# A change to a kernel

A Trainium2 kernel in raw Bass. Each change is traced through the code before it is run; then its result is given, and at the end why.

## The inputs

The reference program's inputs, by name, type and shape:

~~~text
x: float32 [16, 64, 128]
ctx_1024: float32 [16, 64, 128]
mask_BxS2_ik0: int32 [16, 64]
L0_xattn_w_q: float32 [128, 128]
L0_xattn_w_kv: float32 [128, 256]
L0_xattn_w_proj: float32 [128, 128]
L0_xattn_b_proj: float32 [128]
L0_xattn_g_x: float32 [128]
L0_xattn_b_x: float32 [128]
L0_xattn_g_kv: float32 [128]
L0_xattn_b_kv: float32 [128]
L0_ffn_Wq: float32 [16, 128, 64]
L0_ffn_Wk: float32 [16, 128, 64]
L0_ffn_Wv: float32 [16, 8, 128, 64]
L0_ffn_Wo: float32 [16, 8, 64, 128]
L0_ffn_Wsel_v: float32 [16, 8, 128]
L0_ffn_Wsel_o: float32 [16, 8, 128]
L0_ffn_ln1_g: float32 [128]
L0_ffn_ln1_b: float32 [128]
L0_ffn_ln2_g: float32 [128]
L0_ffn_ln2_b: float32 [128]
L0_ffn_W1: float32 [128, 512]
L0_ffn_b1: float32 [512]
L0_ffn_W2: float32 [512, 128]
L0_ffn_b2: float32 [128]
~~~

## The kernel

This version passes the check below. Parts that the changes do not touch are left out, as marked.

~~~python
from contextlib import ExitStack
import numpy as np
import concourse.bass as bass
from concourse import mybir
F32 = mybir.dt.float32
F32R = mybir.dt.float32r
BF16 = mybir.dt.bfloat16
I32 = mybir.dt.int32
ALU = mybir.AluOpType
ACT = mybir.ActivationFunctionType
AX_X = mybir.AxisListType.X
P = 128
BATCH, SEQ, DIM = 16, 64, 128
TILES = BATCH * SEQ // P
# ... lines 15 to 30 left out
C_ALL = C_ROWS + 3 * DIM
# ... lines 32 to 58 left out
class Count:
    def __init__(self, sem, per, first=0):
        self.sem, self.per, self.first = sem, per, first
    def at(self, i, k=None):
        return i * self.per + (self.per if k is None else k) + self.first
# ... lines 64 to 69 left out
        before = 0 if n == QUARTERS - 1 else n * self.per
# ... lines 71 to 75 left out
def layout(inputs, const):
# ... lines 77 to 85 left out
    out = {
# ... lines 87 to 93 left out
        "params": np.concatenate([const, cols] + rows, 1),
    }
    return {n: np.ascontiguousarray(t) for n, t in out.items()}
def build(nc, x, ctx_in, mask, w_x, Wq, Wk, Wv, Wo, Wsel, W1, W2, const_params, const_sel, const_fill, const_idb,
          out):
    st = ExitStack()
    with st:
        def sb(name, shape, dt=F32):
            return st.enter_context(nc.sbuf_tensor(name, shape, dt))
        def sem(name, per=1, first=0):
            return Count(st.enter_context(nc.semaphore(name)), per, first)
# ... lines 105 to 107 left out
        params = sb("params", [P, C_ALL])
        cst = params[:, 0:C_END]
# ... lines 110 to 115 left out
        masked = sb("masked", [P, TILES, P], BF16)
# ... lines 117 to 121 left out
        cols = params[:, C_COLS:C_COLS + 16]
# ... lines 123 to 125 left out
        rows = params[:, C_ROWS:C_ROWS + 3 * DIM].rearrange("p (a d) -> p a d", a=3)
# ... lines 127 to 161 left out
        srcT_lo = sb("srcT_lo", [P, 2, P], F32R)
        sg = sb("sg", [P, 2 * H, E])
        lg_e = sb("lg_e", [P, 2 * H, E])
        top = sb("top", [P, 2, 2 * H])
        eq = sb("eq", [P, 2 * H, E])
        oh1 = sb("oh1", [P, 2 * H, E])
        oh2 = sb("oh2", [P, 2 * H, E])
        l2 = lg_e
        kk = sb("kk", [P, 2 * H])
        gate = sb("gate", [P, 2, 2, H, E])
        go3 = sb("go3", [P, QUADS, 4, 4, E], BF16)
        go_n = sb("go_n", [P, H, E])
        q_T = sb("q_T", [P, HP, P])
        f_mx = sb("f_mx", [P, H])
        att = sb("att", [P, H, SEQ])
        v = sb("v", [P, H, HD])
        f_sum = sb("f_sum", [P, H])
        gy = sb("gy", [P, 4, E, HD])
        f_rc = sb("f_rc", [P, H])
        tail_bn = sb("tail_bn", [P, 2, QUARTERS, QT, 6])
        tail_mv = sb("tail_mv", [P, 2, QUARTERS, QT, 2])
        tail_ve = sb("tail_ve", [P, 2, QUARTERS, 2, QT])
        with ExitStack() as phase_1:
            def sb_1(name, shape, dt=F32):
                return phase_1.enter_context(nc.sbuf_tensor(name, shape, dt))
            wv_hi = sb_1("wv_hi", [P, H, E * HD], F32R)
            wv_lo = sb_1("wv_lo", [P, H, E * HD], F32R)
            qk = sb_1("qk", [P, 2 * H, HD])
            kT = sb_1("kT", [P, HP, P])
            p_f = sb_1("p_f", [P, H, SEQ])
        with ExitStack() as arrival:
            big_w = arrival.enter_context(nc.sbuf_tensor("big_w", [P, H, E * HD], F32))
        wo_lo = sb("wo_lo", [P, H, E * HD], F32R)
        wo_hi = sb("wo_hi", [P, H, E * HD], F32R)
        g_hi = sb("g_hi", [P, 4, HTOK], F32R)
        g_lo = sb("g_lo", [P, 4, HTOK], F32R)
        rot_s = kT[:].rearrange("p k t -> p (k t)").rearrange("p (h n) -> p h n", n=NROT)
        rot_ck = p_f[:, 0:8, :].rearrange("p h s -> p (h s)").rearrange("p (h n) -> p h n", n=NROT)
        gy_flat = gy[:].rearrange("p k e n -> p (k e n)")
        mask_k = gy_flat[:, 0:TILES * P].bitcast(I32).rearrange("p (t s) -> p t s", t=TILES)
        sel = late_w[:, 0:8, :].rearrange("p h s -> p (h s)").bitcast(BF16).rearrange("p (a m) -> p a m", m=P)
        W1_sb = late_w[:, 8:12, :].rearrange("p h s -> p (h s)")
        W2_sb = late_w[:, 12:16, :]
        ps = st.enter_context(nc.psum_tensor("ps", [P, 8, 512], F32))
        Y = [ps[:, 0, :], ps[:, 1, :]]
        A = ps[:, 2:4, :].rearrange("p a b -> p (a b)")
        T = ps[:, 4:6, :].rearrange("p a b -> p (a b)")
        X = ps[:, 6:8, :].rearrange("p a b -> p (a b)")
        X0, X1 = ps[:, 6, :], ps[:, 7, :]
        room = Room(hat=x_hat, nT=x_nT, kT=x_kT, v=x_v, qd=x_qd, p=x_p, mx=x_mx, att=x_att, rc=x_rc,
                    o=x_o, oT=x_oT, X=X, X0=X0, X1=X1)
        spare = qk[:].rearrange("p h n -> p (h n)")
        beside_room = Room(
            hat=spare[:, 0:2 * P].rearrange("p (a d) -> p a d", a=2),
            nT=spare[:, 2 * P:4 * P].rearrange("p (a d) -> p a d", a=2),
            kT=spare[:, 4 * P:5 * P], oT=kT[:, 0, :], o=kT[:, 1, :].rearrange("p (h d) -> p h d", d=XD),
            qd=spare[:, 8 * P:12 * P].rearrange("p (b a h s) -> p b a h s", b=2, a=2, h=2),
            v=v[:, :, HD - XD - 1:HD], p=p_f, mx=f_mx, att=att, rc=f_rc,
            X=ps[:, 0:2, :].rearrange("p a b -> p (a b)"), X0=ps[:, 0, :], X1=ps[:, 1, :])
        def x_o_bank(r, h):
            return (r.X0, r.X1)[h // 8]
        go_quads = go_n[:].rearrange("p (q h) e -> p q h e", q=QUADS)
        def go_part(k):
            return go3[:, :, :, k, :]
        def proj(half):
            return (T, A)[half].rearrange("p (h n) -> p h n", h=H)
        def sum_bank(a):
            return ps[:, 2 + a, 0:HP]
        def last_sum_bank(a):
            return ps[:, 3 + a, 0:HP]
        def oT_banks(i):
            return ps[:, 3:5, :] if i == TILES - 1 else ps[:, 4:6, :]
        def gt_bank(i):
            return ps[:, 3 if i == TILES - 1 else 4, 0:2 * P].bitcast(BF16)
        def at_room(j):
            return beside_room if isinstance(j, int) and j == 1 else room
        loads = {n: sem("ld_" + n) for n in
                 ["sel", "x", "ctx", "mask", "vec", "xw", "qk", "wsel", "ff", "idb"]}
        ld_wv = [sem(f"ld_wv{k}") for k in range(H // 2)]
        ld_wo = [sem(f"ld_wo{k}") for k in range(HP)]
# ... lines 242 to 247 stand in the diff
        xs_mx, xs_e, xs_pt = sem("xs_mx"), sem("xs_e"), sem("xs_pt")
        xs_att, xs_pv, xs_rc, xs_o = sem("xs_att"), sem("xs_pv"), sem("xs_rc"), sem("xs_o")
        xs_ot, xs_otc, xs_pj, xs_x2 = sem("xs_ot"), sem("xs_otc"), sem("xs_pj"), sem("xs_x2")
        xs_b, xs_keep = sem("xs_b"), sem("xs_keep")
        fs_bn, fs_mv, fs_r, fs_src = sem("fs_bn"), sem("fs_mv"), sem("fs_r", 4), sem("fs_src")
        g_tp, g_srcT, g_g, g_lg, g_top = sem("g_tp"), sem("g_srcT"), sem("g_g"), sem("g_lg"), sem("g_top", 11)
        g_one, g_sig, g_gate = sem("g_one"), sem("g_sig"), sem("g_gate", 2)
        f_srcT, f_gate, f_q, f_k, f_qkev = sem("f_srcT"), sem("f_gate"), sem("f_q"), sem("f_k"), sem("f_qkev", 2)
        f_low = sem("f_low")
        f_go, f_gt, f_got, f_rot = sem("f_go", 5), sem("f_gt"), sem("f_got"), sem("f_rot", 4)
        f_raq, f_rak = sem("f_raq", 2), sem("f_rak", 2)
        f_qt, f_kt, f_qb, f_kb = sem("f_qt"), sem("f_kt"), sem("f_qb"), sem("f_kb")
        f_s, f_m, f_e = sem("f_s"), sem("f_m"), sem("f_e")
        f_pt, f_att, f_pv, f_rcs = sem("f_pt"), sem("f_att"), sem("f_pv"), sem("f_rcs")
        f_add, f_sm, f_otev, f_pvh = sem("f_add"), sem("f_sm"), sem("f_otev"), sem("f_pvh", 2)
        f_y, f_vg, f_es = sem("f_y", H), sem("f_vg", H), sem("f_es", 3 * H // 2)
        f_esd = sem("f_esd")
        SUM_ON_DVE = (2, 7)
        ON_POOL = [pair for pair in range(HP) if pair not in SUM_ON_DVE]
        STEPS = HP * E
        DIRECT = 3
        ORDER = ((0, 3, 4, 1, 5, 6, 2, 7), (3, 0, 4, 5, 1, 6, 7, 2))
        PER_PAIR = E - DIRECT
        SPLIT_STEPS = HP * PER_PAIR
        LATE = 2
        VEC_LOADS, FF_LOADS = 2, 2
        p_bc, p_gm, p_main = sem("p_bc", STEPS), sem("p_gm", STEPS), sem("p_main", STEPS)
        wo_rounded, wo_split, p_hi = sem("wo_rounded"), sem("wo_split"), sem("p_hi", SPLIT_STEPS)
        p_lo, p_low = sem("p_lo", SPLIT_STEPS), sem("p_low", SPLIT_STEPS)
        WO_PIECES = H // 2
        TAIL_SHIFT = 27
        AHEAD = 4
        MID = (DIRECT + E + 1) // 2
        PE_AT = (3, 4, 8, 27, 34)
        DVE_AT = (3, 14, 18, 22)
        ACT_AT = (6, 16, 20, 30)
        ROUND_AT = (9, 16, 26, 34)
        LOW_AT = (5, 8, 10, 12, 24, 26, 28, 31, 36, 38, 42, 44)
        BIAS_AT = (50, 52)
        def early_tails(s, at, tail):
            for n in range(2):
                for k, t in at:
                    if s - TAIL_SHIFT * n == t:
                        tail(n, k)
        def late_tails(steps, tail):
            for k in range(steps):
                tail(QUARTERS - 2, k)
                tail(QUARTERS - 1, k)
        def step(s):
            quad, j = s // (2 * E), s % (2 * E)
            return quad, j % 2, ORDER[j % 2][j // 2]
        def direct(s):
            return step(s)[2] < DIRECT
        def splits(s):
            return sum(not direct(t) for t in range(s + 1))
        t_acc, t_rt, t_bn, t_mv = [quarter_sem(*a) for a in (("t_acc",), ("t_rt",), ("t_bn", QT), ("t_mv", QT))]
        t_half = quarter_sem("t_half")
        t_r, t_z, t_zt, t_y1 = [quarter_sem(*a) for a in (("t_r", 2), ("t_z", QT), ("t_zt",), ("t_y1",))]
        t_h, t_relu, t_o = [quarter_sem(*a) for a in (("t_h", 4), ("t_relu", 4), ("t_o",))]
        t_z2, t_z2t, u_bn = [quarter_sem(*a) for a in (("t_z2",), ("t_z2t",), ("u_bn", QT))]
        u_mv, u_r, u_g = [quarter_sem(*a) for a in (("u_mv", QT), ("u_r", 2), ("u_g", QT))]
        u_out, u_st, u_x2 = quarter_sem("u_out", QT), quarter_sem("u_st", 16), sem("u_x2")
        block = st.enter_context(nc.Block())
        def first(i):
            return isinstance(i, int) and i == 0
        out_tok = out.rearrange("(t b) s d -> (b s) t d", b=2)
        wo_part = [w[:, :, :].rearrange("p (a b) n -> p a (b n)", b=2).rearrange("p a (e n) -> p a e n", e=E)
                   for w in (wo_hi, wo_lo)]
        g_ring = [x_att[:, 8 * k:8 * k + 8, :].rearrange("p h s -> p (h s)") for k in range(RING - 4)]
        g_ring += [gy[:, k, :, :].rearrange("p e n -> p (e n)") for k in range(4)]
        wo_now = big_w[:, :, :].rearrange("p (a b) n -> p a (b n)", b=2).rearrange("p a (e n) -> p a e n", e=E)
        LAST_SPLIT = max(s for s in range(STEPS) if not direct(s))
        acc = [(ps[:, 6, :], ps[:, 7, :]), (ps[:, 3, :], ps[:, 4, :])]
        BC = [ps[:, 2, :], ps[:, 0, :], ps[:, 1, :], ps[:, 5, :]]
        def tail_banks(n):
            a, h0, h1 = (0, 1, 5) if n == QUARTERS - 1 else (6, 7, 2) if n == QUARTERS - 2 else (6, 7, 7)
            return ps[:, a, 0:QTOK], [ps[:, h0, 0:QTOK], ps[:, h1, 0:QTOK]]
        def columns(n):
            return slice(n % 2 * QTOK, (n % 2 + 1) * QTOK)
        att_flat, qT_flat = att[:, :, :].rearrange("p h s -> p (h s)"), q_T[:].rearrange("p k s -> p (k s)")
# ... lines 328 to 333 left out
        def _(sp):
            sp.dma_start(x_all[:], x).then_inc(loads["x"].sem, 16)
            sp.dma_start(c_all[:], ctx_in).then_inc(loads["ctx"].sem, 16)
            sp.dma_start(params[:], const_params).then_inc(loads["vec"].sem, 16)
# ... lines 338 to 361 left out
        def _(pe):
# ... lines 363 to 374 left out
            def x_scores(j, half):
                r = at_room(j)
                def fill(c):
                    return pe.matmul(r.X[:, 512 * c:512 * c + 512], fill_row[:],
                                     masked[:, j, :].unsqueeze(1).broadcast_to([P, 4, P]), start=True,
                                     stop=False, skip_group_check=True)
                def eight_heads(g0, g1):
                    for k in range(4):
                        pair, b = k // 2, k % 2
                        for g in (g0, g1):
                            at = SEQ * (2 * (2 * g + pair) + b)
                            mm = pe.matmul(r.X[:, at:at + SEQ],
                                           r.qd[32 * g:32 * g + 32, b, pair].rearrange("p h s -> p (h s)"),
                                           r.kT[32 * g:32 * g + 32, SEQ * b:SEQ * b + SEQ], start=False,
                                           stop=(g % 2 == 1 and k == 3), skip_group_check=True)
                    return mm
                if half == 0:
                    pe.wait_ge(xs_qk.sem, xs_qk.at(j))
                    if j >= 2:
                        pe.wait_ge(g_lg.sem, g_lg.at(j - 1))
                    fill(0)
                    fill(1)
                    eight_heads(0, 2).then_inc(xs_sa.sem, 1)
                else:
                    pe.wait_ge(xs_sa.sem, xs_sa.at(j))
                    eight_heads(1, 3).then_inc(xs_s.sem, 1)
            def x_ptrans(j):
                r = at_room(j)
                pe.wait_ge(xs_e.sem, xs_e.at(j))
                for k in range(8):
                    mm = pe.transpose(r.X[:, P * k:P * k + P], r.p[:, 2 * k:2 * k + 2, :].rearrange(
                        "p h s -> p (h s)"), ident)
                mm.then_inc(xs_pt.sem, 1)
            def x_values(j, half):
                r = at_room(j)
                if half == 0:
                    pe.wait_ge(xs_att.sem, xs_att.at(j))
                for k in range(XH // 2 * half, XH // 2 * (half + 1)):
                    for b in range(2):
                        h = (k + XH // 2 * b) % XH
                        rows = slice(SEQ * b, SEQ * b + SEQ)
                        mm = pe.matmul(x_o_bank(r, h)[rows, (XD + 1) * (h % 8):(XD + 1) * (h % 8 + 1)],
                                       r.att[rows, h, :], r.v[rows, h, :], start=True, stop=True)
                if half == 1:
                    mm.then_inc(xs_pv.sem, 1)
            def x_otrans(j):
                r = at_room(j)
                pe.wait_ge(xs_o.sem, xs_o.at(j))
                pe.transpose(r.X1[:, 0:P], r.o[:, :, :].rearrange("p h d -> p (h d)"), ident).then_inc(xs_ot.sem, 1)
            def x_out(j):
                r = at_room(j)
                pe.wait_ge(xs_otc.sem, xs_otc.at(j))
                pe.matmul(r.X1[:, P:2 * P], r.oT[:], wproj_sb, start=True, stop=True).then_inc(xs_pj.sem, 1)
            def g_transpose(g):
                pe.wait_ge(fs_src.sem, fs_src.at(g))
                pe.transpose(X1[:, 3 * P:4 * P], src_all[:, g, :], ident).then_inc(g_tp.sem, 1)
            def g_logits(g):
                pe.wait_ge(g_srcT.sem, g_srcT.at(g))
                pe.matmul(X1[:, P:3 * P], srcT[:, g % 2], wsel_sb[:], start=True, stop=True).then_inc(g_g.sem, 1)
            def f_project(i, half):
                w, dst, done = ((Wq_sb, T, f_q), (Wk_sb, A, f_k))[half]
                pe.wait_ge(g_srcT.sem, g_srcT.at(i))
                if i > 0 and half == 0:
                    pe.wait_ge(f_att.sem, f_att.at(i, 0))
                if i > 0 and half == 1:
                    pe.wait_ge(f_e.sem, f_e.at(i, 0))
                for c in range(2):
                    mm = pe.matmul(dst[:, 512 * c:512 * c + 512], srcT[:, i % 2],
                                   w[:, 8 * c:8 * c + 8, :].rearrange("p h s -> p (h s)"), start=True, stop=True)
                mm.then_inc(done.sem, 1)
            def residual(hf):
                if hf == 0:
                    pe.wait_ge(xs_x2.sem, xs_x2.at(TILES - 1))
                for t in range(HT):
                    pe.matmul(acc[hf][0][:, P * t:P * t + P], src_all[:, HT * hf + t, :], ident, start=(t == 0),
                              stop=False, skip_group_check=True)
            def f_value(i, h):
                if h < 2 and not first(i):
                    pe.wait_ge(f_vg.sem, f_vg.at(i, h - 1))
                if h >= 2:
                    pe.wait_ge(f_vg.sem, f_vg.at(i, h - 1))
                if h == 0:
# ... lines 457 to 464 stand in the diff
                pe.matmul(Y[h % 2], lo, wv_hi[:, h, :], start=False, stop=True).then_inc(f_y.sem, 1)
            def f_turn(i, half, dst, done):
                added = (f_raq, f_rak)[half]
                pe.wait_ge(added.sem, added.at(i))
                for k in range(8):
                    mm = pe.transpose(dst[:, P * k:P * k + P],
                                      qk[:, H * half + 2 * k:H * half + 2 * k + 2, :].rearrange(
                                          "p h s -> p (h s)"), ident)
                mm.then_inc(done.sem, 1)
            def f_qtrans(i):
                if not first(i):
                    pe.wait_ge(f_rcs.sem, f_rcs.at(i, 0))
                f_turn(i, 0, A, f_qt)
            def f_ktrans(i):
                if not first(i):
                    pe.wait_ge(f_otev.sem, f_otev.at(i, 0))
                f_turn(i, 1, T, f_kt)
            def f_scores(i, half):
                if half == 0:
                    pe.wait_ge(f_qb.sem, f_qb.at(i))
                    pe.wait_ge(f_kb.sem, f_kb.at(i))
                for n in range(HP * half, HP * (half + 1)):
                    for a in range(2):
                        k, b = (n + HP * a) % H // 2, n % 2
                        rows, at = slice(HD * a, HD * a + HD), SEQ * (2 * k + b)
                        mm = pe.matmul(A[rows, at:at + SEQ], q_T[rows, k, SEQ * b:SEQ * b + SEQ],
                                       kT[rows, k, SEQ * b:SEQ * b + SEQ], start=True, stop=True)
                if half == 1:
                    mm.then_inc(f_s.sem, 1)
            def f_ptrans(i):
                pe.wait_ge(f_e.sem, f_e.at(i))
                if i > 0:
                    pe.wait_ge(f_got.sem, f_got.at(i - 1))
                for k in range(8):
                    mm = pe.transpose(T[:, P * k:P * k + P], p_f[:, 2 * k:2 * k + 2, :].rearrange(
                        "p h s -> p (h s)"), ident)
                mm.then_inc(f_pt.sem, 1)
            def d_gtrans(i):
                pe.wait_ge(f_go.sem, f_go.at(i))
                if i < TILES - 1:
                    pe.wait_ge(f_kb.sem, f_kb.at(i + 1))
                if i == TILES - 1:
                    pe.wait_ge(f_otev.sem, f_otev.at(i))
                for q in range(QUADS):
                    mm = pe.transpose(gt_bank(i)[:, P * q:P * q + P], go3[:, q].rearrange("p h s e -> p (h s e)"),
                                      identb[:])
                mm.then_inc(f_gt.sem, 1)
            def d_values(i, half):
                if half == 0:
                    pe.wait_ge(f_att.sem, f_att.at(i))
                    if i == TILES - 1:
                        pe.wait_ge(f_es.sem, f_es.at(i, 3 * len(ON_POOL)))
                        pe.wait_ge(f_esd.sem, len(SUM_ON_DVE))
                    else:
                        pe.wait_ge(f_es.sem, f_es.at(i))
                    if not (isinstance(i, int) and i == TILES - 1):
                        pe.wait_ge(f_raq.sem, f_raq.at(i + 1))
                for bank in range(2):
                    if half == 1:
                        pe.wait_ge(f_pvh.sem, f_pvh.at(i, bank + 1))
                    for k in range(4 * bank, 4 * bank + 4):
                        for b in range(2):
                            a, rows = (b + half) % 2, slice(SEQ * b, SEQ * b + SEQ)
                            at = P * (k % 4) + SEQ * b
                            mm = pe.matmul(oT_banks(i)[HD * a:HD * a + HD, bank, at:at + SEQ],
                                           v[rows, 2 * k + a, :], att[rows, 2 * k + a, :], start=True, stop=True)
                    if half == 0:
                        mm.then_inc(f_pvh.sem, 1)
                if half == 1:
                    mm.then_inc(f_pv.sem, 1)
            def d_sums(i):
                pe.wait_ge(f_add.sem, f_add.at(i))
                if i == TILES - 1:
                    pe.wait_ge(f_otev.sem, f_otev.at(i))
                if not (isinstance(i, int) and i == TILES - 1):
                    pe.wait_ge(f_rot.sem, f_rot.at(i + 1))
                by_batch = f_sum[:, :].rearrange("p (k b) -> p b k", b=2)
                for a in range(2):
                    own = slice(HD * a, HD * a + HD)
                    for b in range(2):
                        bank = last_sum_bank(a) if i == TILES - 1 else sum_bank(a)
                        mm = pe.matmul(bank[SEQ * b:SEQ * b + SEQ, :], ident[own, own], by_batch[own, b, :],
                                       start=True, stop=True)
                mm.then_inc(f_sm.sem, 1)
            def tile(i, d, g, x):
                f_value(i, 0)
                f_value(i, 1)
                if i > 0:
                    f_project(i, 0)
                    f_project(i, 1)
                if x is not None:
                    x_transpose(x)
                f_value(i, 2)
                f_value(i, 3)
                if x is not None:
                    x_project(x)
                if g is not None:
                    g_transpose(g)
                if d is not None:
                    d_values(d, 0)
                    d_values(d, 1)
                    d_sums(d)
                if g is not None:
                    g_logits(g)
                f_value(i, 4)
                f_value(i, 5)
                if x is not None:
                    x_scores(x, 0)
                    x_scores(x, 1)
                f_qtrans(i)
                f_value(i, 6)
                f_value(i, 7)
                f_ktrans(i)
                f_value(i, 8)
                f_value(i, 9)
                f_scores(i, 0)
                f_scores(i, 1)
                f_value(i, 10)
                f_value(i, 11)
                if d is not None:
                    d_gtrans(d)
                if x is not None:
                    x_ptrans(x)
                f_value(i, 12)
                f_value(i, 13)
                if x is not None:
                    x_values(x, 0)
                    x_values(x, 1)
                f_value(i, 14)
                if x is not None:
                    x_otrans(x)
                f_value(i, 15)
                if i == TILES - 1:
                    residual(0)
# ... lines 599 to 604 stand in the diff
            x_transpose(1)
            x_project(0)
            x_project(1)
# ... lines 608 to 620 stand in the diff
            pe.wait_ge(loads["qk"].sem, 32)
            f_project(0, 0)
# ... lines 623 to 630 stand in the diff
                tile(i, i - 1, i + 1, i + 2)
            tile(TILES - 2, TILES - 3, TILES - 1, None)
            tile(TILES - 1, TILES - 2, None, None)
            def spread_two(hf, s):
                if hf == 1 and s < 4:
                    pe.wait_ge(p_gm.sem, p_gm.at(0, STEPS + s - 2))
                if s >= 4:
                    pe.wait_ge(p_gm.sem, p_gm.at(hf, s - 2))
                for k in (s, s + 1):
                    if hf == 0 and k in (1, 2):
                        pe.wait_ge(f_vg.sem, f_vg.at(TILES - 1, H - 2 + k))
                    if hf == 0 and k == 3:
                        pe.wait_ge(f_att.sem, f_att.at(TILES - 1))
                    quad, pair, e = step(k)
                    rows = slice(HD * pair, HD * pair + HD)
                    pe.matmul(BC[k % 4], sel[rows, pair * E + e, :],
                              goT_all[rows, quad, hf * HTOK:(hf + 1) * HTOK], start=True,
                              stop=True).then_inc(p_bc.sem, 1)
            def by_head(hf, w, moving, first_pass=False, last_pass=False):
                for a in range(2):
                    rows = slice(HD * a, HD * a + HD)
                    mm = pe.matmul(acc[hf][a], w[rows], moving[rows], start=first_pass and a == 1, stop=last_pass,
                                   skip_group_check=True)
                return mm
            def main(hf, s):
                quad, pair, e = step(s)
                hp = 2 * quad + pair
                if direct(s):
                    pe.wait_ge(p_gm.sem, p_gm.at(hf, s + 1))
                    by_head(hf, wo_now[:, hp, e, :], g_ring[(STEPS * hf + s) % RING], s == 0).then_inc(p_main.sem, 1)
                else:
                    q = splits(s) - 1
                    hi, lo = [w[:, hp, e, :] for w in wo_part]
                    pe.wait_ge(p_hi.sem, p_hi.at(hf, q + 1))
                    by_head(hf, lo, g_hi[:, q % 4, :])
                    by_head(hf, hi, g_hi[:, q % 4, :]).then_inc(p_main.sem, 1)
            def low(hf, s):
                q = splits(s) - 1
                quad, pair, e = step(s)
                pe.wait_ge(p_lo.sem, p_lo.at(hf, q + 1))
                by_head(hf, wo_part[0][:, 2 * quad + pair, e, :], g_lo[:, q % 4, :],
                        last_pass=(s == LAST_SPLIT)).then_inc(p_low.sem, 1)
            def experts(beside):
                for t in range(2 * STEPS + LATE):
                    ahead, s, late = t + AHEAD, t % STEPS, t - LATE
                    if t % 2 == 0 and ahead < 2 * STEPS:
                        if ahead == STEPS:
                            pe.wait_ge(f_otev.sem, f_otev.at(last))
                            pe.wait_ge(f_got.sem, f_got.at(last))
                        spread_two(ahead // STEPS, ahead % STEPS)
                    if t < 2 * STEPS:
                        if t < 2 * E and s in (0, 1, 4):
                            pe.wait_ge(wo_split.sem, {0: 2, 1: 3, 4: 4}[s])
                        elif t < STEPS and s % (2 * E) == 0:
                            pe.wait_ge(wo_split.sem, 4 * (s // (2 * E)) + 4)
                        main(t // STEPS, s)
                    if late >= 0 and not direct(late % STEPS):
                        low(late // STEPS, late % STEPS)
                    if t < 2 * STEPS:
                        beside(t // STEPS, s)
            def turn_back(src, ready, n, done):
                pe.wait_ge(*ready.at(n))
                for t in range(QT):
                    mm = pe.transpose(tail_banks(n)[0][:, P * t:P * t + P], src[:, P * t:P * t + P], ident)
                mm.then_inc(done.of(n), 1)
            def tail_rows(n):
                if n > 0:
                    pe.wait_ge(*u_g.at(n - 1 if n < QUARTERS - 1 else n - 2))
                if n == 0:
                    pe.wait_ge(loads["ff"].sem, 16 * FF_LOADS)
                    pe.wait_ge(*t_acc.at(1))
                turn_back(r1T[:, columns(n)], t_acc, n, t_rt)
            def tail_columns(n):
                turn_back(z_t[:, columns(n)], t_z, n, t_zt)
            def tail_last(n):
                turn_back(z2T[:, columns(n)], t_z2, n, t_z2t)
            def tail_hidden(n, k):
                if k == 0:
                    pe.wait_ge(*t_y1.at(n))
                if n < QUARTERS - 2 and k >= 1:
# ... lines 711 to 755 left out
        def _(act):
# ... lines 757 to 772 left out
            def x_center(j):
                r = at_room(j)
                act.wait_ge(xs_r.sem, xs_r.at(0 if j < HEAD_TILES else 1))
                if j >= HEAD_TILES + 1:
# ... lines 777 to 807 left out
            def f_take_gates(i):
                act.wait_ge(g_gate.sem, g_gate.at(i))
                if not first(i):
# ... lines 811 to 895 left out
            act.wait_ge(set_pool.sem, 1)
# ... lines 897 to 958 left out
            def first_half(s):
# ... lines 960 to 967 left out
                if s in ROUND_AT:
                    round_wo(4 + ROUND_AT.index(s))
# ... lines 970 to 974 left out
        def _(dve):
            def x_stats(lo, hi):
                for j in range(lo, hi):
                    dve.bn_stats(x_bn[:, 0, j, :], x_all[:, j, :]).then_inc(xs_bn.sem, 1)
                    dve.bn_stats(x_bn[:, 1, j, :], c_all[:, j, :]).then_inc(xs_bn.sem, 1)
                dve.wait_ge(xs_bn.sem, 2 * hi)
                for j in range(lo, hi):
                    for k in range(2):
                        dve.bn_aggr(x_mv[:, k, j, :], x_bn[:, k, j, :]).then_inc(xs_mv.sem, 1)
            def x_bias(j):
                if not first(j):
# ... lines 986 to 1069 left out
            def f_gate_value(i, h):
# ... lines 1071 to 1073 left out
                if i == TILES - 1 and h % 2 == 0 and h >= 4:
                    old = h // 2 - 2
                    if old in SUM_ON_DVE:
                        dve.wait_ge(f_esd.sem, SUM_ON_DVE.index(old) + 1)
                    else:
                        dve.wait_ge(f_es.sem, f_es.at(i, 3 * ON_POOL.index(old) + 3))
                elif h % 2 == 0 and (h >= 4 or not first(i)):
# ... lines 1081 to 1101 left out
            def d_reciprocal(i):
                dve.wait_ge(f_sm.sem, f_sm.at(i))
                banks = ps[:, 3:5, 0:HP] if i == TILES - 1 else ps[:, 2:4, 0:HP]
# ... lines 1105 to 1119 left out
                if d is not None:
                    d_sum(d)
                if g is not None and i > 0:
                    x_end(g)
                f_gate_value(i, 0)
                f_gate_value(i, 1)
                f_rope(i, 0)
                f_rot_q(i)
                f_rope(i, 1)
                f_gate_value(i, 2)
                if g is not None:
                    g_top2(g, 0, 1)
                f_gate_value(i, 3)
                if x is not None:
                    x_blocks(x)
                if d is not None:
                    d_divide(d)
                f_gate_value(i, 4)
                f_gate_value(i, 5)
                if d is not None:
                    d_go_rest(d)
                if g is not None:
                    g_top2(g, 1, 2)
                    g_top2(g, 2, 3)
                if x is not None:
                    x_soft(x)
                if g is not None:
                    g_top2(g, 3, 4)
                f_gate_value(i, 6)
                f_gate_value(i, 7)
                if i == TILES - 1:
                    wo_low(0, 0)
                if g is not None:
                    g_top2(g, 4, 5)
                f_gate_value(i, 8)
                if g is not None:
                    g_top2(g, 5, 6)
                    g_top2(g, 6, 7)
                f_gate_value(i, 9)
                if i == TILES - 1:
                    wo_low(0, 1)
                if d is not None:
                    d_go_low(d)
                f_soft(i)
                f_gate_value(i, 10)
                f_gate_value(i, 11)
                if g is not None:
                    g_top2(g, 7, 8)
                    g_top2(g, 8, 9)
                f_gate_value(i, 12)
                if g is not None:
                    g_top2(g, 9, 10)
                f_gate_value(i, 13)
                if i == TILES - 1:
                    wo_low(1, 0)
                if x is not None:
                    x_divide(x)
                if g is not None:
                    g_top2(g, 10, 11)
                f_gate_value(i, 14)
                if g is not None:
                    g_top2(g, 11, 12)
                    f_low_part(g)
                f_gate_value(i, 15)
                if g is not None:
                    g_top2(g, 12, 13)
                if x is not None:
                    x_bias(x)
            def wv_low(k):
                dve.wait_ge(wv_rounded.sem, k + 1)
                dve.tensor_tensor(wv_lo[:, 2 * k:2 * k + 2, :], wv_raw[:, 2 * k:2 * k + 2, :],
                                  wv_hi[:, 2 * k:2 * k + 2, :].bitcast(F32), ALU.subtract).then_inc(wv_split_dve.sem, 1)
            dve.wait_ge(loads["x"].sem, 16)
            dve.wait_ge(loads["ctx"].sem, 16)
            x_stats(0, HEAD_TILES)
            dve.wait_ge(loads["mask"].sem, 16)
            dve.tensor_scalar(keep_k[:], mask_k, 0.0, None, ALU.not_equal).then_inc(set_dve.sem, 1)
            dve.tensor_scalar(masked[:], mask_k, 0.0, None, ALU.is_equal).then_inc(set_dve.sem, 1)
            dve.wait_ge(loads["vec"].sem, 16 * VEC_LOADS)
            dve.wait_ge(set_dve.sem, 2)
# ... lines 1200 to 1221 stand in the diff
            tile(TILES - 2, TILES - 3, TILES - 1, None)
            tile(TILES - 1, TILES - 2, None, None)
            def tail_take(n):
                dve.wait_ge(p_low.sem, p_low.at(n // 2))
                dve.tensor_copy(r1T[:, columns(n)], acc[n // 2][0][:, columns(n)]).then_inc(t_half.of(n), 1)
                dve.wait_ge(*t_half.at(n))
                dve.tensor_tensor(r1T[:, columns(n)], acc[n // 2][1][:, columns(n)], r1T[:, columns(n)],
                                  ALU.add).then_inc(t_acc.of(n), 1)
            def tail_stats(n, k, ready, bn, mv):
                dve.wait_ge(*ready.at(n))
                for t in range(QT):
                    dve.bn_stats(tail_bn[:, k, n, t, :], tail_banks(n)[0][:, P * t:P * t + P]).then_inc(bn.of(n), 1)
                dve.wait_ge(*bn.at(n))
                for t in range(QT):
                    dve.bn_aggr(tail_mv[:, k, n, t, :], tail_bn[:, k, n, t, :]).then_inc(mv.of(n), 1)
            def tail_center(n):
                dve.wait_ge(*t_mv.at(n))
                dve.wait_ge(*t_r.at(n))
                for t in range(QT):
                    dve.tensor_scalar(z_t[:, columns(n)][:, P * t:P * t + P], tail_banks(n)[0][:, P * t:P * t + P],
                                      tail_mv[:, 0, n, t, 0:1], tail_ve[:, 0, n, 1, t:t + 1],
                                      ALU.subtract, ALU.mult).then_inc(t_z.of(n), 1)
            def tail_second(n):
                dve.wait_ge(*t_o.at(n))
                dve.scalar_tensor_tensor(out=z2T[:, columns(n)], in0=tail_banks(n)[0], scalar=COL["b2"],
                                         in1=y1T[:, columns(n)], op0=ALU.add, op1=ALU.add).then_inc(t_z2.of(n), 1)
            def tail_gain(n):
                dve.wait_ge(*u_mv.at(n))
                for t in range(QT):
                    dve.scalar_tensor_tensor(out=z_t[:, columns(n)][:, P * t:P * t + P],
                                             in0=tail_banks(n)[0][:, P * t:P * t + P],
                                             scalar=tail_mv[:, 1, n, t, 0:1], in1=rows[:, 1, :], op0=ALU.subtract,
                                             op1=ALU.mult).then_inc(u_g.of(n), 1)
            def tail_end(n, t):
                if n == 0 and t == 0:
                    dve.wait_ge(u_x2.sem, 2)
                dve.wait_ge(*u_g.at(n))
                dve.wait_ge(*u_r.at(n))
                dve.scalar_tensor_tensor(out=x_all[:, n * QT + t, :], in0=z_t[:, columns(n)][:, P * t:P * t + P],
                                         scalar=tail_ve[:, 1, n, 1, t:t + 1], in1=x2_all[:, n * QT + t, :],
                                         op0=ALU.mult, op1=ALU.add).then_inc(u_out.of(n), 1)
            def tail_bias(half):
                own = slice(HT * half, HT * half + HT)
                dve.tensor_tensor(x2_all[:, own], x2_all[:, own], rows[:, 2, :].unsqueeze(1).broadcast_to([P, HT, DIM]),
                                  ALU.add).then_inc(u_x2.sem, 1)
            def tail(n, k):
                if k == 0:
                    tail_stats(n, 0, t_rt, t_bn, t_mv)
                elif k == 1:
                    tail_center(n)
                elif k == 2:
                    tail_second(n)
                elif k == 3:
                    tail_stats(n, 1, t_z2t, u_bn, u_mv)
                elif k == 4:
                    tail_gain(n)
                else:
                    tail_end(n, k - 5)
            def first_half(s):
                if s == 1:
                    wo_low(1, 1)
                if s == DVE_AT[0]:
                    d_sum(TILES - 1)
                if s == DVE_AT[1]:
                    d_reciprocal(TILES - 1)
                if s == DVE_AT[1] + 1:
                    d_gates(TILES - 1)
                if s == DVE_AT[2]:
                    d_go_rest(TILES - 1)
                if s == DVE_AT[3]:
                    d_go_low(TILES - 1)
                if s in LOW_AT:
                    n = LOW_AT.index(s)
                    wo_low(2 + n // 2, n % 2)
                if s in BIAS_AT:
                    tail_bias(BIAS_AT.index(s))
            def second_half(s):
                if s == 5:
                    tail_take(0)
                if s == 7:
# ... lines 1302 to 1327 left out
        def _(pool):
# ... lines 1329 to 1355 left out
            def g_gates(g):
# ... lines 1357 to 1359 left out
                if not first(g):
# ... lines 1361 to 1369 left out
            def f_expert_sum(i, pair):
                if i == TILES - 1 and pair in SUM_ON_DVE:
                    return
                n = ON_POOL.index(pair) if i == TILES - 1 else pair
# ... lines 1374 to 1379 left out
                if pair == 0 and not first(i):
# ... lines 1381 to 1402 left out
            pool.memset(go3[:], 0.0).then_inc(set_pool.sem, 1)
            pool.wait_ge(set_pool.sem, 1)
            x_rstd(0, 0, HEAD_TILES)
            x_rstd(1, HEAD_TILES, TILES)
            def wv_low(k):
                pool.wait_ge(wv_rounded.sem, k + 1)
                pool.tensor_tensor(wv_lo[:, 2 * k:2 * k + 2, :], wv_raw[:, 2 * k:2 * k + 2, :],
                                   wv_hi[:, 2 * k:2 * k + 2, :].bitcast(F32), ALU.subtract).then_inc(wv_split.sem, 1)
            wv_low(4)
            f_rstd(0)
            wv_low(5)
            wv_low(6)
# ... lines 1415 to 1467 left out
~~~

## The check

Each version is built for the chip and then run in the instruction-level simulator with its race detector on. The run must end, and the outputs must be finite and agree with the reference within bounds. A version can fail by a data race, a semaphore race, a deadlock, NaN or inf, wrong values, a read of memory that it has not written, or a refusal by the build. The simulator fills memory that was never written with NaN and refuses most reads of bytes that still belong to an earlier tile.

## Change 1, to the kernel above

~~~diff
--- before.py
+++ after.py
@@ -242,6 +242,8 @@
         wv_rounded, wv_split, wv_split_dve = sem("wv_rounded"), sem("wv_split"), sem("wv_split_dve")
         set_dve, set_pool = sem("set_dve"), sem("set_pool")
         HEAD_TILES = 2
+        WV_DVE, WV_POOL = (0, 1, 2, 3, 7), (4, 5, 6)
+        BUSY = (26, 20, 8, 8, 14, 3)
         xs_bn, xs_mv, xs_r, xs_hat = sem("xs_bn"), sem("xs_mv"), sem("xs_r", 9), sem("xs_hat", 2)
         xs_tp, xs_n, xs_proj = sem("xs_tp"), sem("xs_n", 2), sem("xs_proj")
         xs_qk, xs_sa, xs_s = sem("xs_qk", 3), sem("xs_sa"), sem("xs_s")
@@ -457,8 +459,10 @@
                     pe.wait_ge(f_low.sem, f_low.at(i))
                     if first(i):
                         pe.wait_ge(xs_x2.sem, xs_x2.at(1))
-                        pe.wait_ge(wv_split.sem, 3)
-                        pe.wait_ge(wv_split_dve.sem, 5)
+                if first(i) and h % 2 == 0 and h // 2 in WV_DVE:
+                    pe.wait_ge(wv_split_dve.sem, WV_DVE.index(h // 2) + 1)
+                if first(i) and h % 2 == 0 and h // 2 in WV_POOL:
+                    pe.wait_ge(wv_split.sem, WV_POOL.index(h // 2) + 1)
                 hi, lo = srcT_hi[:, i % 2], srcT_lo[:, i % 2]
                 pe.matmul(Y[h % 2], hi, wv_hi[:, h, :], start=True, stop=False)
                 pe.matmul(Y[h % 2], hi, wv_lo[:, h, :], start=False, stop=False)
@@ -599,6 +603,13 @@
                 f_ptrans(i)
                 if x is not None:
                     x_out(x)
+            def keep_busy(src, bank, n):
+                for k in range(n):
+                    pe.matmul(ps[:, bank, :], src[:, 0:P], src[:, 0:512], start=True, stop=True)
+            ones_b = v[:, :, :].rearrange("p h n -> p (h n)").bitcast(BF16)
+            cst_b = params[:, 0:256].bitcast(BF16)
+            pe.wait_ge(set_pool.sem, 1)
+            keep_busy(ones_b, 3, BUSY[0])
             pe.wait_ge(loads["vec"].sem, 16 * VEC_LOADS)
             pe.wait_ge(loads["xw"].sem, 16)
             x_transpose(0)
@@ -608,13 +619,16 @@
             x_scores(0, 0)
             x_scores(0, 1)
             x_scores(1, 0)
+            keep_busy(cst_b, 3, BUSY[1])
             x_ptrans(0)
             x_scores(1, 1)
             x_values(0, 0)
             x_values(0, 1)
+            keep_busy(cst_b, 3, BUSY[2])
             x_otrans(0)
+            x_out(0)
             x_ptrans(1)
-            x_out(0)
+            keep_busy(cst_b, 3, BUSY[3])
             g_transpose(0)
             pe.wait_ge(loads["wsel"].sem, 16)
             g_logits(0)
@@ -623,8 +637,10 @@
             f_project(0, 1)
             x_values(1, 0)
             x_values(1, 1)
+            keep_busy(cst_b, 6, BUSY[4])
             x_otrans(1)
             x_out(1)
+            keep_busy(cst_b, 6, BUSY[5])
             pe.wait_ge(loads["idb"].sem, 16)
             tile(0, None, 1, 2)
             for i in range(1, TILES - 2):
@@ -1200,22 +1216,23 @@
             dve.wait_ge(set_pool.sem, 1)
             x_blocks(0)
             x_blocks(1)
-            x_stats(HEAD_TILES, TILES)
             dve.wait_ge(loads["vec"].sem, 16 * VEC_LOADS)
             x_bias(0)
             x_soft(0)
+            x_stats(HEAD_TILES, TILES)
             x_soft(1)
-            for k in range(3):
-                wv_low(k)
+            wv_low(0)
             x_divide(0)
+            wv_low(1)
             x_end(0)
+            wv_low(2)
             x_bias(1)
             wv_low(3)
             f_low_part(0)
             g_top2(0, 0, 13)
-            wv_low(7)
             x_divide(1)
             x_end(1)
+            wv_low(7)
             tile(0, None, 1, 2)
             for i in range(1, TILES - 2):
                 tile(i, i - 1, i + 1, i + 2)
~~~

### Trace

1. The hunks in order.
 - Hunk 1 adds the Python tuples `WV_DVE`, `WV_POOL` and `BUSY`.
 - Hunk 2 replaces the two full waits in `f_value` (`wv_split` 3, `wv_split_dve` 5) by one wait per even h. It touches `wv_hi` and `wv_lo`.
 - Hunk 3 adds `keep_busy`, `ones_b` (a view of `v`), `cst_b` (a view of `params`), a PE wait on `set_pool`, and 26 matmuls into bank 3.
 - Hunk 4 adds 20, 8 and 8 matmuls into bank 3 and moves `x_out(0)` ahead of `x_ptrans(1)`.
 - Hunk 5 adds 14 and 3 matmuls into bank 6.
 - Hunk 6 reorders the DVE prologue: `x_stats(HEAD_TILES, TILES)` and several `wv_low` calls move later.

2. The per-pair waits. The DVE's new call order is `wv_low(0)`, (1), (2), (3), (7), with one increment each, so counts 1 to 5 mean pairs 0, 1, 2, 3, 7. PE asks for 1 at h=0, 2 at h=2, 3 at h=4, 4 at h=6, and `WV_DVE.index(7)+1` = 5 at h=14. Pool prints `wv_low(4)`, (5), (6); PE asks for 1, 2, 3 at h=8, 10, 12. The totals 5 and 3 agree with the removed waits. Odd h uses the second half of the same slice `2*k:2*k+2`, already covered. VectorE's queue is strict FIFO by the Trainium skill's PSUM page. On Pool, each core takes its share in order, so the later increment cannot stand for an unfinished earlier instruction. Each count has one meaning.

3. Does PE also need the rounding of `wv_hi`? `wv_low(k)` waits for `wv_rounded` k+1 and reads `wv_hi[:, 2 * k:2 * k + 2, :]`, so the split count implies the rounding of that pair. The terms of h=0 no longer wait for pair 7, and they do not read it. What the old full wait ordered indirectly depends on where `wv_raw` lies, and that definition is left out. The `wv_hi` and `wv_lo` slices themselves are covered.

4. Can the split waits block for ever? The DVE issues `wv_low(7)` after `x_end(1)` and before `tile(0, ...)`. `x_end(1)` needs PE's `x_out(1)`, which stands before PE's tile 0. PE's h=14 wait therefore waits for something that precedes the DVE's tile 0. Pool's pairs 5 and 6 follow `f_rstd(0)`, which follows the DVE's statistics in `x_end(0)`. PE reaches `x_out(0)`, on which that rests, well before tile 0. No cycle appears.

5. Operands of `keep_busy`. `v` is [P, H, HD] fp32, flattened to 1024 words, hence 2048 bf16. `params[:, 0:256]` gives 512 bf16. `src[:, 0:P]` is 128 stationary columns and `src[:, 0:512]` is 512 moving columns. `ps[:, bank, :]` is 512 fp32, which is exactly one bank. Both operands are bf16 in SBUF and the output is fp32 in PSUM, the only place TensorE writes. `start=True, stop=True` overwrites and adds nothing.

6. Who wrote `ones_b` before the first read? PE waits `set_pool` 1. The printed increment is on `pool.memset(go3[:], 0.0)`, followed by Pool's own wait for 1. The memset of `v` would have to come earlier on Pool, among the left-out lines 1381 to 1402. The name `ones_b`, and the view `v[:, :, HD - XD - 1:HD]` used as values with a column beyond XD, suggest that `v` is filled with ones there. Whether the fill covers heads 0 to 3 in full (256 words) is not printed. If only a column were filled, the read would cover memory that was never written. This stays open.

7. Who overwrites `v` while the filler reads it? `beside_room.v` must receive projection 1 before `x_values(1, 0)`. That projection comes from PE's `x_project(1)`, which stands after the filler. Matmuls start and complete in program order by the TensorE page, so that projection's completion signal covers the 26 reads. The writing line itself is left out, but its data cannot exist earlier.

8. `cst_b`. `sp.dma_start(params[:], const_params)` fills every column, and PE waits `loads["vec"]` for 16 * `VEC_LOADS` = 32 before the first `cst_b` filler. The bytes are written. Could fp32 halves read as bf16 be NaN? An identity gives 0x3f80 and 0x0000, both finite. Arbitrary fp32 low halves could have an all-ones exponent. The content of columns 128 to 255 is left out. Any such value would sit only in bank 3 or 6, so the question is whether a later instruction consumes it.

9. Bank 3 after the fillers. Bank 3 is the upper half of `A`. The printed early work is in `X` (banks 6, 7) for tile 0 and in banks 0, 1 for tile 1. The next printed writer of bank 3 is `f_project(0, 1)`, with `start=True` over both banks of `A`, on the same PE queue and after the last bank 3 filler. Its readers wait for `f_k`. `x_transpose` and `x_project` are left out; their room fields point at X, X0 and X1. The open score groups of `x_scores(1, 0)` are in banks 0 and 1, and clearing of bits is per bank, so a filler between `x_scores(1, 0)` and `x_scores(1, 1)` leaves them alone.

10. Bank 6 at `keep_busy(cst_b, 6, BUSY[4])`. It is `X0` of tile 0's room. `x_values(0, ...)` put heads 0 to 7 there, and the DVE's `x_divide(0)` reads them. PE passed `pe.wait_ge(xs_o.sem, xs_o.at(j))` in `x_otrans(0)` long before, which closes that reader. `x_out(0)`, `g_transpose(0)` and `g_logits(0)` use X1, bank 7, so `x_end(0)` and the gate readers are in another bank. Tile 1's `x_divide(1)` and `x_end(1)` read banks 0 and 1. The next user is `x_transpose(2)` in tile 0, on PE. No printed access collides.

11. `x_out(0)` moved. It waits `xs_otc` 1, then writes `X1[:, P:2 * P]`. `x_otrans(0)` stands just before it and gives `xs_ot`, the copier's input. A cycle would need the copier to wait first for `x_ptrans(1)`, which PE now issues later. The copier's order is left out. The former PE order also had `x_otrans(0)` ahead of `x_ptrans(1)`, so copying oT(0) first is consistent with it but not proved. In bank 7, `g_transpose(0)` waits `fs_src`, which comes after `x_end(0)` has read the result.

12. `x_stats(2, 8)` after `x_soft(0)`. It adds 12 to the earlier 4 and waits `2 * hi` = 16; the count is right. It reads j from 2 to 7, and `x_bias(0)` and `x_soft(0)` are for tile 0. Pool's `x_rstd(1, ...)` comes later in time, which delays `wv_low(4)`. Does `x_soft(0)` need that? Its scores need tiles 0 and 1 centred, with `xs_r.at(0)` for j < 2. Only an ACT order that centres tile 2 before tile 0's scores would close a cycle, and that order is unseen.

13. The moved `wv_low` calls relax the waits ahead of the two divides: `x_divide(0)` now follows `wv_rounded` 1 instead of 3, and `x_divide(1)` no longer follows 8. The DVE path `x_soft(1)`, `x_divide(0)`, `x_end(0)` matches PE's `x_scores(1, 1)`, `x_values(0)`, `x_otrans(0)`, `x_out(0)`.

14. Weighing. No printed line shows a fault. The riskiest access is the first read of `ones_b`, ordered by `pe.wait_ge(set_pool.sem, 1)`, with coverage of `v` resting on an unseen memset. Next come the bf16 reinterpretation of `params` and the moved `x_out(0)`. The split counts close exactly, and the scratch banks are overwritten before use. The forecast is that the version passes.

Verdict before the run: it passes the check (chance of passing: 77 in 100).

### Result

The version produced NaN or inf.

~~~text
NonfiniteError: params has 223 nan elements, 0.34027099609375%
~~~

## Trying a fix

Step 8 raised this fault but excused values left in scratch banks. The operand itself is refused: `params[:, 0:256].bitcast(BF16)` gives 128 * 512 = 65536 elements, and 223 of them are the message's 0.34027099609375 %. The filler needs finite bf16; `masked` holds only 0 and 1.

~~~diff
--- before.py
+++ after.py
@@ -608,5 +608,5 @@
                     pe.matmul(ps[:, bank, :], src[:, 0:P], src[:, 0:512], start=True, stop=True)
             ones_b = v[:, :, :].rearrange("p h n -> p (h n)").bitcast(BF16)
-            cst_b = params[:, 0:256].bitcast(BF16)
+            cst_b = masked[:].rearrange("p t s -> p (t s)")
             pe.wait_ge(set_pool.sem, 1)
             keep_busy(ones_b, 3, BUSY[0])
~~~

`masked` is real bf16, written whole by one DVE `is_equal`; the scores on PE read it before every `cst_b` filler, and no printed line writes it again. Its 1024 columns cover the 512 read. The `ones_b` filler ran earlier on PE without a message. What remains is a second, hidden fault: the moved `x_out(0)`, the scratch banks 3 and 6, or the waits split by pair. Chance of passing: 80 in 100.

The patched version passed the check.

The run confirms that finite operands in `cst_b` end the report; the patched version was not run on a chip. The patch takes the NaN out of the operand, but as far as the printed lines show it changes no result that the kernel uses, so what it does is satisfy the check. It adds no wait: all the fillers and their counts stay, and `x_scores(0, 0)` already reads tile 0 of `masked` before the `cst_b` fillers, which read tiles 0 to 3. One DVE instruction writes all the tiles, but the lines that order PE after it are left out; for that order the text rests on the run, which reported no race. `ones_b` still reads fp32 `v` as bf16; it passed, but its safety rests on what fills `v`. The split waits and the moved `x_out(0)` passed only together with the rest.

## Why change 1 failed

The deciding rule is the check's "NaN or inf": it is applied to a tile that the fillers read, not only to an output. Before the change no printed line viewed `params` as bf16, and an fp32 word can be finite while its low half is not.

A chip would likely be unharmed: in bank 3 `f_project(0, 1)` overwrites with `start=True`, as the Trainium skill's PSUM page describes, and nothing printed reads the fillers' results.

The trace in hindsight. Step 8 named the hazard ("Arbitrary fp32 low halves could have an all-ones exponent") and then set it aside with "so the question is whether a later instruction consumes it". That assumed a NaN matters only once its product is read, but the matmul reads the operand whether or not bank 3 is read later.

The printed lines pointed that way. `params` comes from `sb("params", [P, C_ALL])`, whose default is `F32`, and `layout` concatenates `const`, `cols` and `rows` into it; no printed line restricts columns 0 to 255 to words with harmless low halves. Step 8's identity example covers only such words.

Step 14 then ranked `ones_b` above it, and its forecast that the version passes was wrong. `ones_b` is unchanged in the patched version, so that doubt was no fault under the check. Step 9's overwrite argument stands, but answers a different question.

To carry over. When a filler or warm-up matmul reads fp32 data through a bf16 bitcast, ask whether every half-word that it reads is a finite bf16 number, even if the product is thrown away. This checker rejects the NaN in the operand itself.
